# A change to a kernel

A Trainium2 kernel in Tile for eight cores. Each change is traced through the code before it is run; then its result is given, and at the end why.

## The inputs

From the reference program:

~~~python
kernel_name = 'mk_recurrent_d1_jaxref_r8_8102f9'
~~~

The reference program's inputs, by name, type and shape, before any split over the cores:

~~~text
L0_attn_x: bfloat16 [8, 1024, 128]
L0_attn_W_qk: bfloat16 [128, 1024]
L0_attn_b_qk: bfloat16 [1024]
L0_attn_W_v: bfloat16 [128, 512]
L0_attn_b_v: bfloat16 [512]
L0_attn_W_out: bfloat16 [512, 128]
L0_attn_b_out: bfloat16 [128]
L0_attn_ln_gamma: bfloat16 [128]
L0_attn_ln_beta: bfloat16 [128]
L0_ffn_Wg: bfloat16 [8, 128]
L0_ffn_W1: bfloat16 [8, 256, 128]
L0_ffn_b1: bfloat16 [8, 256]
L0_ffn_W2: bfloat16 [8, 256, 128]
L0_ffn_b2: bfloat16 [8, 256]
L0_ffn_W3: bfloat16 [8, 128, 256]
L0_ffn_b3: bfloat16 [8, 128]
~~~

## The kernel

This version passes the check below.

~~~python
from concourse import mybir
import concourse.bass as bass
BF = mybir.dt.bfloat16
F32 = mybir.dt.float32
U32 = mybir.dt.uint32
I32 = mybir.dt.int32
AF = mybir.ActivationFunctionType
ALU = mybir.AluOpType
AX = mybir.AxisListType
P = 128
NT = 8
H = 8
NE = 8
CAP = 384
NSLOT = NE * CAP
EPS = 1e-5
SHIFT = 40.0
RS2 = 2 ** -0.5
BURST = 26
def input_shard_spec():
    return {"L0_attn_x": (("core_a", "core_b", "hbm"), None, None)}
def kernel(tc, ins, outs):
    body(tc, ins, outs)
def body(tc, ins, outs):
    nc = tc.nc
    out = outs[0]
    x = ins["L0_attn_x"]
    V, A, G, T, SP = nc.vector, nc.scalar, nc.gpsimd, nc.tensor, nc.sync
    with tc.sbuf_pool(name="c", bufs=1) as c, tc.sbuf_pool(name="w", bufs=2) as w, \
            tc.tile_pool(name="dr", bufs=1, space=bass.MemoryType.DRAM) as dr, \
            tc.psum_pool(name="ps_s", bufs=2) as ps_s, tc.psum_pool(name="ps_o", bufs=2) as ps_o, \
            tc.psum_pool(name="ps_m", bufs=2) as ps_m:
        y_t = {}
        def mt(shape, dt, name):
            while len(lag) >= (1 if y_t else 2):
                lag.pop(0)()
            return ps_m.tile(shape, dt, name=name, tag="m")
        bad = c.tile([1, 1], I32, name="bad")
        region = tc.manual_schedule()
        region.__enter__()
        x_sb = c.tile([P, NT, P], BF, name="x_sb")
        xv = x[0, :, :].rearrange("(p t) d -> p t d", p=P)
        SP.dma_start(out=x_sb[:, 0:4, :], in_=xv[:, 0:4, :])
        SP.dma_start(out=x_sb[:, 4:8, :], in_=xv[:, 4:8, :])
        wqk = c.tile([P, 1024], BF, name="wqk")
        SP.dma_start(out=wqk[:], in_=ins["L0_attn_W_qk"][:, :])
        wg_n = c.tile([NE, P], BF, name="wg_n")
        SP.dma_start(out=wg_n[:], in_=ins["L0_ffn_Wg"][:, :])
        bqk = c.tile([4, 256], BF, name="bqk")
        SP.dma_start(out=bqk[:], in_=ins["L0_attn_b_qk"][:].rearrange("(c f) -> c f", c=4))
        wv = c.tile([P, 512], BF, name="wv")
        SP.dma_start(out=wv[:], in_=ins["L0_attn_W_v"][:, :])
        A.preload_act_table(AF.Sqrt)
        ident = c.tile([P, P], BF, name="ident")
        G.memset(ident[:], 0.0)
        G.affine_select(out=ident[:], in_=ident[:], pattern=[[-1, P]], compare_op=ALU.not_equal,
                        fill=1.0, base=0, channel_multiplier=1)
        zer = c.tile([P, 3 * P], BF, name="zer")
        V.memset(zer[:], 0.0)
        epst = c.tile([P, 1], F32, name="epst")
        V.memset(epst[:], EPS)
        xg_d = dr.tile([NSLOT, P], BF, name="xg_d")
        eo_d = dr.tile([NSLOT, P], BF, name="eo_d")
        SP.dma_start(out=xg_d[:, :].rearrange("(p a r) h -> p a (r h)", p=P, a=8),
                     in_=zer[:].unsqueeze(1).to_broadcast([P, 8, 3 * P]))
        w1T = c.tile([P, 1, 2048], BF, name="w1T")
        w2T = c.tile([P, 1, 2048], BF, name="w2T")
        w3T = c.tile([P, 2, 1024], BF, name="w3T")
        SP.dma_start_transpose(out=w1T[:], in_=ins["L0_ffn_W1"][:, :, :].rearrange("e f h -> (e f) h"))
        SP.dma_start_transpose(out=w2T[:], in_=ins["L0_ffn_W2"][:, :, :].rearrange("e f h -> (e f) h"))
        b1n = c.tile([NE, 256], BF, name="b1n")
        SP.dma_start(out=b1n[:], in_=ins["L0_ffn_b1"][:, :])
        b2n = c.tile([NE, 256], BF, name="b2n")
        SP.dma_start(out=b2n[:], in_=ins["L0_ffn_b2"][:, :])
        wo = c.tile([P, 4, P], BF, name="wo")
        SP.dma_start(out=wo[:], in_=ins["L0_attn_W_out"][:, :].rearrange("(c p) h -> p c h", p=P))
        SP.dma_start_transpose(out=w3T[:], in_=ins["L0_ffn_W3"][:, :, :].rearrange("e h f -> (e h) f"))
        bvn = c.tile([4, P], BF, name="bvn")
        SP.dma_start(out=bvn[:], in_=ins["L0_attn_b_v"][:].rearrange("(c f) -> c f", c=4))
        bo = c.tile([1, P], BF, name="bo")
        SP.dma_start(out=bo[:], in_=ins["L0_attn_b_out"][:].rearrange("(o h) -> o h", o=1))
        bet = c.tile([P, P], BF, name="bet")
        SP.dma_start(out=bet[:], in_=ins["L0_attn_ln_beta"][:].rearrange("(o h) -> o h", o=1).broadcast_to([P, P]))
        b3b = c.tile([P, NE * P], BF, name="b3b")
        SP.dma_start(out=b3b[:], in_=ins["L0_ffn_b3"][:, :].rearrange("(o e) h -> o (e h)", o=1).broadcast_to([P, NE * P]))
        gam = c.tile([P, P], BF, name="gam")
        SP.dma_start(out=gam[:], in_=ins["L0_attn_ln_gamma"][:].rearrange("(o h) -> o h", o=1).broadcast_to([P, P]))
        iotaE = c.tile([P, 2, NT, NE], U32, name="iotaE")
        G.iota(iotaE[:], pattern=[[0, 2 * NT], [1, NE]], base=0, channel_multiplier=0)
        eC = c.tile([P, NT, NE], F32, name="eC")
        G.iota(eC[:], pattern=[[0, NT], [CAP, NE]], base=0, channel_multiplier=0, allow_small_or_imprecise_dtypes=True)
        onesP = c.tile([P, P], BF, name="onesP")
        G.memset(onesP[:], 1.0)
        lst = c.tile([P, P], BF, name="lst")
        G.affine_select(out=lst[:], in_=onesP[:], pattern=[[1, P]], compare_op=ALU.is_gt,
                        fill=0.0, base=0, channel_multiplier=-1)
        st = c.tile([P, NT, 3], F32, name="st")
        rstd = c.tile([P, NT], F32, name="rstd")
        xn = c.tile([P, NT, P], BF, name="xn")
        xnT = c.tile([P, NT * P], BF, name="xnT")
        xT = c.tile([P, NT * P], BF, name="xT")
        def stats(pr):
            V.bn_stats(out=st[:, 2 * pr:2 * pr + 2, :].rearrange("p a b -> p (a b)"),
                       in_=x_sb[:, 2 * pr:2 * pr + 2, :].rearrange("p t d -> p d t"))
        sd = c.tile([P, NT], F32, name="sd")
        def sdev(hf):
            sl = slice(4 * hf, 4 * hf + 4)
            A.activation(out=sd[:, sl], in_=st[:, sl, 2], func=AF.Sqrt, bias=epst[:], scale=1.0 / P)
        def recip(hf):
            sl = slice(4 * hf, 4 * hf + 4)
            V.reciprocal(out=rstd[:, sl], in_=sd[:, sl])
        units_on = []
        def warm(n, cols=384):
            ps = ps_o.tile([P, 1, 512], F32, name="o", tag="o") if units_on else ps_s.tile([P, 2, 512], F32, name="s", tag="s")
            for _ in range(n):
                T.matmul(ps[:, 0, 0:cols], zer[:, 0:P], zer[:, 0:cols], start=True, stop=True)
        def norm_x(eng, t):
            eng.tensor_scalar(out=xn[:, t, :], in0=x_sb[:, t, :], scalar1=st[:, t, 1:2], scalar2=rstd[:, t:t + 1],
                              op0=ALU.subtract, op1=ALU.mult)
        lag = []
        hold = [False]
        def evict_later(f):
            if hold[0]:
                lag.append(f)
            else:
                f()
        def flush():
            while lag:
                lag.pop(0)()
        def trans(dst, srcs, name, pool=None):
            n = len(srcs)
            tp = mt([P, 512], BF, name) if pool is None else pool.tile([P, 2048], BF, name="s", tag="s")
            for i, s in enumerate(srcs):
                T.transpose(tp[:, i * P:(i + 1) * P], s, ident[:])
            evict_later(lambda: V.tensor_copy(out=dst, in_=tp[:, 0:n * P]))
        qT = [c.tile([P, 1024], BF, name=f"qT{i}") for i in range(4)]
        kT = [c.tile([P, 1024], BF, name=f"kT{i}") for i in range(4)]
        vA = c.tile([P, NT, H, 65], BF, name="vA")
        wqk_v = wqk[:].rearrange("p (c f j) -> p c f j", c=4, j=2)
        bqf = c.tile([P, 2, 4], F32, name="bqf")
        def proj(i, j, hf, eng="v"):
            ps = mt([P, 512], F32, "pj")
            T.matmul(ps[:], wqk_v[:, i, :, j], xnT[:, hf * 512:(hf + 1) * 512], start=True, stop=True)
            dst = (qT if j == 0 else kT)[i][:, hf * 512:(hf + 1) * 512]
            evict_later(lambda: V.tensor_scalar(out=dst, in0=ps[:], scalar1=bqf[:, j, i:i + 1], scalar2=None, op0=ALU.add))
        def proj_v(t):
            ps = mt([P, 512], F32, "pv_")
            T.matmul(ps[:], xnT[:, t * P:(t + 1) * P], wv[:], start=True, stop=True)
            evict_later(lambda: V.tensor_copy(out=vA[:, t, :, 0:64], in_=ps[:].rearrange("p (h d) -> p h d", h=H)))
        units = []
        blks = []
        for (i, t0, nt) in [(0, 0, 4), (0, 4, 4), (1, 0, 4), (1, 4, 4), (2, 0, 4), (3, 0, 4), (2, 4, 2), (3, 4, 2),
                            (2, 6, 2), (3, 6, 2)]:
            kpu = 4 // nt
            b = len(blks)
            blks.append((i, t0, nt, len(units), 8 // kpu))
            for u in range(8 // kpu):
                units.append((i, t0, nt, [u * kpu + k for k in range(kpu)], b, u))
        NU = len(units)
        s_tiles, p_tiles = {}, {}
        emitted = set()
        def S(u):
            emitted.add(u)
            i, t0, nt, kts, b, _ = units[u]
            Q = nt * P
            s = ps_s.tile([P, 2, 512], F32, name="s", tag="s")
            for k, kt in enumerate(kts):
                for a in range(2):
                    T.matmul(s[:, a, k * Q:(k + 1) * Q], kT[i][a * 64:(a + 1) * 64, kt * P:(kt + 1) * P],
                             qT[i][a * 64:(a + 1) * 64, t0 * P:(t0 + nt) * P], start=True, stop=True)
            s_tiles[u] = s
        def E(u):
            pt = w.tile([P, 2, 512], BF, name="pt", tag="pt", bufs=16)
            A.activation(out=pt[:], in_=s_tiles.pop(u)[:], func=AF.Exp, scale=0.125, bias=-SHIFT)
            p_tiles[u] = pt
        o_tiles = {}
        oT = [c.tile([P, 1024], BF, name=f"oT{i}") for i in range(4)]
        rcall = c.tile([P, 2, 4, NT], F32, name="rcall")
        def PV(*us):
            for a in range(2):
                for u in us:
                    i, t0, nt, kts, b, k0 = units[u]
                    Q = nt * P
                    one = nt <= 2
                    if b not in o_tiles:
                        o_tiles[b] = [ps_o.tile([P, 512], F32, name="o", tag="o") for _ in range(1 if one else 2)]
                    pt = p_tiles[u]
                    o = o_tiles[b][0 if one else a]
                    for k, kt in enumerate(kts):
                        for j in range(nt):
                            off = ((a * nt + j) if one else j) * 65
                            T.matmul(o[:, off:off + 65], pt[:, a, k * Q + j * P:k * Q + (j + 1) * P], vA[:, kt, 2 * i + a, :],
                                     start=(kt == 0 and j == 0 and (a == 0 or not one)), stop=(kt == NT - 1 and j == nt - 1 and (a == 1 or not one)))
            for u in us:
                p_tiles.pop(u)
        on_t = {}
        dma_blks = (0, 1, 2, 3)
        def onorm(b):
            for f in onorm_ops(b):
                f()
        def onorm_ops(b):
            ops = []
            i, t0, nt, _, _ = blks[b]
            on = w.tile([P, nt, 2, 64], BF, name="on", tag="on")
            ob = o_tiles.pop(b)
            na = 2 // len(ob)
            for n, o in enumerate(ob):
                ov = o[:, 0:na * nt * 65].rearrange("p (a j d) -> p a j d", a=na, j=nt)
                rc = rcall[:, n * na:(n + 1) * na, i, t0:t0 + nt]
                ops.append(lambda ov=ov, rc=rc: V.reciprocal(out=rc, in_=ov[:, :, :, 64]))
                ops.append(lambda n=n, ov=ov, rc=rc: V.tensor_tensor(
                    out=on[:, :, n * na:(n + 1) * na, :].rearrange("p j a d -> p a j d"), in0=ov[:, :, :, 0:64],
                    in1=rc.unsqueeze(3).to_broadcast([P, na, nt, 64]), op=ALU.mult))
            on_t[b] = on
            return ops
        def otrans(b, pool=None):
            i, t0, nt, _, _ = blks[b]
            on = on_t.pop(b)
            if b in dma_blks:
                for j in range(nt):
                    SP.dma_start_transpose(out=oT[i][:, (t0 + j) * P:(t0 + j + 1) * P].unsqueeze(1), in_=on[:, j, :, :].rearrange("p a d -> p (a d)"))
                return
            trans(oT[i][:, t0 * P:(t0 + nt) * P], [on[:, j, :, :].rearrange("p a d -> p (a d)") for j in range(nt)], "tpo", pool)
        wgT = c.tile([P, 2 * NE], BF, name="wgT")
        slot = c.tile([P, 2, NT], U32, name="slot")
        w12 = c.tile([P, 2, NT], F32, name="w12")
        gt = {}
        def g_wg(part):
            if part == 0:
                gt["sm"] = c.tile([NE, 1], F32, name="wgs")
                V.tensor_reduce(out=gt["sm"][:], in_=wg_n[:], op=ALU.add, axis=AX.X)
            elif part == 1:
                gt["nm"] = c.tile([NE, 1], F32, name="wgm")
                V.tensor_scalar(out=gt["nm"][:], in0=gt["sm"][:], scalar1=1.0 / P, scalar2=None, op0=ALU.mult)
            else:
                nm = gt["nm"]
                hl = c.tile([NE, 2, P], BF, name="wghl")
                V.tensor_scalar(out=hl[:, 0, :], in0=wg_n[:], scalar1=nm[:], scalar2=None, op0=ALU.subtract)
                V.scalar_tensor_tensor(out=hl[:, 1, :], in0=wg_n[:], scalar=nm[:], in1=hl[:, 0, :], op0=ALU.subtract, op1=ALU.subtract)
                gt["hl"] = hl
        def biasT():
            tp = mt([P, 512], BF, "tpg")
            bv = bqk[:].rearrange("c (f j) -> c f j", j=2)
            for j in range(2):
                T.transpose(tp[:, 4 * j:4 * j + 4], bv[:, :, j], ident[0:4, 0:4])
            V.tensor_copy(out=bqf[:], in_=tp[:, 0:8].rearrange("p (j c) -> p j c", j=2))
        def g_wgT():
            tp = mt([P, 512], BF, "tpg")
            for j in range(2):
                T.transpose(tp[:, 8 * j:8 + 8 * j], gt["hl"][:, j, :], ident[0:8, 0:8])
            V.tensor_copy(out=wgT[:], in_=tp[:, 0:16])
        def g_logits():
            lp = mt([P, NT, NE], F32, "lp")
            for t in range(NT):
                for j in range(2):
                    T.matmul(lp[:, t, :], xT[:, t * P:(t + 1) * P], wgT[:, j * NE:(j + 1) * NE], start=(j == 0), stop=(j == 1))
            lg = c.tile([P, NT, NE], F32, name="lg")
            V.tensor_copy(out=lg[:], in_=lp[:])
            gt["lg"] = lg
        def g_top():
            m8 = c.tile([P, NT, 8], F32, name="m8")
            for t in range(NT):
                V.max(out=m8[:, t, :], in_=gt["lg"][:, t, :])
            gt["m8"] = m8
        def g_idx():
            i8 = c.tile([P, NT, 8], U32, name="i8")
            gt["i8"] = i8
            for t in range(NT):
                V.max_index(out=i8[:, t, :], in_max=gt["m8"][:, t, :], in_values=gt["lg"][:, t, :])
        def g_mask():
            mk = c.tile([P, 2, NT, NE], BF, name="mk")
            V.tensor_tensor(out=mk[:], in0=iotaE[:], op=ALU.is_equal,
                            in1=gt["i8"][:, :, 0:2].rearrange("p t k -> p k t").unsqueeze(3).to_broadcast([P, 2, NT, NE]))
            gt["mk"] = mk
        def g_sum():
            mk = gt["mk"]
            M = c.tile([P, NT, NE], BF, name="M")
            V.tensor_tensor(out=M[:], in0=mk[:, 0, :, :], in1=mk[:, 1, :, :], op=ALU.add)
            gt["M"] = M
        def g_pos():
            M = gt["M"]
            pp = mt([P, NT, NE], F32, "pp")
            T.matmul(pp[:, :, :], lst[:], M[:, :, :], start=True, stop=False)
            for dd in range(1, NT):
                T.matmul(pp[:, dd:NT, :], onesP[:], M[:, 0:NT - dd, :], start=False, stop=(dd == NT - 1))
            posC = c.tile([P, NT, NE], F32, name="posC")
            V.tensor_tensor(out=posC[:], in0=pp[:], in1=eC[:], op=ALU.add)
            gt["posC"] = posC
        def g_slot1():
            ms = c.tile([P, 2, NT, NE], F32, name="ms")
            V.tensor_tensor(out=ms[:], in0=gt["posC"][:].unsqueeze(1).to_broadcast([P, 2, NT, NE]), in1=gt["mk"][:], op=ALU.mult)
            gt["ms"] = ms
        def g_slot2():
            slf = c.tile([P, 2, NT], F32, name="slf")
            V.tensor_reduce(out=slf[:], in_=gt["ms"][:], op=ALU.add, axis=AX.X)
            V.tensor_copy(out=slot[:], in_=slf[:])
        def pop1():
            if lag:
                lag.pop(0)()
        scat = []
        def g_scatter():
            for t in range(NT):
                for k in range(2):
                    ins_ = G.indirect_dma_start(out=xg_d[:, :], out_offset=bass.IndirectOffsetOnAxis(ap=slot[:, k, t:t + 1], axis=0),
                                                in_=xn[:, t, :], in_offset=None, oob_is_err=False)
                    if scat:
                        tc.declare_no_dep(ins_.ins, group="scat", reason="scatters write disjoint rows")
                    ins_ = ins_.ins
                    tc.add_to_no_dep_group("scat", ins_)
                    scat.append(ins_)
        gd = c.tile([P, NT], F32, name="gd")
        gw = c.tile([P, NT], F32, name="gw")
        def g_w1():
            V.tensor_tensor(out=gd[:], in0=gt["m8"][:, :, 0], in1=gt["m8"][:, :, 1], op=ALU.subtract)
            V.tensor_tensor(out=gd[:], in0=gd[:], in1=rstd[:], op=ALU.mult)
        def g_w2():
            A.activation(out=gw[:], in_=gd[:], func=AF.Tanh, scale=0.5)
        okt = c.tile([P, 2], F32, name="okt")
        def check_counts():
            pm = w.tile([P, NT, NE], F32, name="pm")
            mx = w.tile([P, 1], F32, name="pmx")
            V.tensor_tensor(out=pm[:], in0=gt["posC"][:], in1=eC[:], op=ALU.subtract)
            V.tensor_tensor(out=pm[:], in0=pm[:], in1=gt["M"][:], op=ALU.mult)
            V.tensor_reduce(out=mx[:], in_=pm[:].rearrange("p t e -> p (t e)"), op=ALU.max, axis=AX.X)
            V.tensor_scalar(out=okt[:, 0:1], in0=mx[:], scalar1=CAP - 0.5, scalar2=None, op0=ALU.is_lt)
        okr = c.tile([P, 8 * NT], F32, name="okr")
        def check_sums(part):
            rc = rcall[:].rearrange("p a i t -> p (a i t)")
            if part == 0:
                V.tensor_scalar(out=okr[:], in0=rc, scalar1=1e25, scalar2=okt[:, 0:1], op0=ALU.is_le, op1=ALU.mult)
            elif part == 1:
                V.scalar_tensor_tensor(out=okr[:], in0=rc, scalar=1e-30, in1=okr[:], op0=ALU.is_ge, op1=ALU.mult)
            else:
                V.tensor_reduce(out=gt["r", 6][:, 2 * P:2 * P + 1], in_=okr[:], op=ALU.min, axis=AX.X)
        def g_weights():
            for k in range(2):
                V.tensor_scalar(out=w12[:, k, :], in0=gw[:], scalar1=0.5 - k, scalar2=0.5, op0=ALU.mult, op1=ALU.add)
        bT = c.tile([P, 2, 2, NE], F32, name="bT")
        cst = c.tile([P, P], BF, name="cst")
        G.memset(cst[:], 0.0)
        xgT = c.tile([P, NE, CAP], BF, name="xgT")
        sg, hTs = {}, {}
        def consts():
            tp = mt([P, 512], BF, "tpc")
            for k, bn in enumerate((b1n, b2n)):
                bv = bn[:].rearrange("e (c f) -> e f c", c=2)
                for cc in range(2):
                    o = (k * 2 + cc) * 8
                    T.transpose(tp[:, o:o + 8], bv[:, :, cc], ident[0:8, 0:8])
            T.transpose(tp[:, 32:36], bvn[:], ident[0:4, 0:4])
            V.tensor_copy(out=bT[:].rearrange("p k c e -> p (k c e)"), in_=tp[:, 0:32])
            bvb = c.tile([P, 4], BF, name="bvb")
            V.tensor_copy(out=bvb[:], in_=tp[:, 32:36])
            gt["bvb"] = bvb
        def consts2():
            cp = mt([1, P], F32, "cp")
            for i in range(4):
                T.matmul(cp[:], gt["bvb"][:, i:i + 1], wo[:, i, :], start=(i == 0), stop=(i == 3))
            V.tensor_tensor(out=cst[0:1, :], in0=cp[:], in1=bo[:], op=ALU.add)
        def xload():
            for q in range(4):
                ld = SP.dma_start_transpose(out=xgT[:, 2 * q:2 * q + 2, :].rearrange("p a b -> p (a b)").unsqueeze(1),
                                            in_=xg_d[2 * q * CAP:(2 * q + 2) * CAP, :])
                for si in scat:
                    tc.add_manual_dep(ld.ins, si.name,
                                      mybir.DependencyInfo(mybir.DependencyClass.Sync, mybir.DependencyReason.DATA), reason="all scattered rows")
        def silu(e):
            g = ps_s.tile([P, 2, 512], F32, name="s", tag="s")
            sg[e] = w.tile([P, 2, CAP], BF, name="sg", tag="sg", bufs=8)
            for fc in range(2):
                T.matmul(g[:, fc, 0:CAP], w1T[:, 0, (2 * e + fc) * P:(2 * e + fc + 1) * P], xgT[:, e, :], start=True, stop=True)
            for fc in range(2):
                A.activation(out=sg[e][:, fc, :], in_=g[:, fc, 0:CAP], func=AF.Silu, bias=bT[:, 0, fc, e:e + 1], scale=1.0)
        def vhalf(e, fc):
            if fc == 0:
                hTs[e] = w.tile([P, 2, CAP], BF, name="hT", tag="hT", bufs=8)
            v = mt([P, CAP], F32, "v")[:]
            n = 2 * e + fc
            T.matmul(v, w2T[:, 0, n * P:(n + 1) * P], xgT[:, e, :], start=True, stop=True)
            V.scalar_tensor_tensor(out=hTs[e][:, fc, :], in0=v, scalar=bT[:, 1, fc, e:e + 1], in1=sg[e][:, fc, :], op0=ALU.add, op1=ALU.mult)
        def eout(e):
            flush()
            eo = mt([P, 3, P], F32, "eo")
            for j in range(3):
                for fc in range(2):
                    T.matmul(eo[:, j, :], hTs[e][:, fc, j * P:(j + 1) * P], w3T[:, fc, e * P:(e + 1) * P], start=(fc == 0), stop=(fc == 1))
            eos = w.tile([P, 3, P], BF, name="eos", tag="eos", bufs=3)
            V.tensor_tensor(out=eos[:], in0=eo[:], in1=b3b[:, e * P:(e + 1) * P].unsqueeze(1).to_broadcast([P, 3, P]), op=ALU.add)
            SP.dma_start(out=eo_d[e * CAP:(e + 1) * CAP, :].rearrange("(j p) h -> p j h", p=P), in_=eos[:])
        G2 = c.tile([P, NT, P], F32, name="G2")
        U2 = c.tile([P, NT, P], F32, name="U2")
        bx = c.tile([P, NT, P], F32, name="bx")
        eg = c.tile([P, NT, 2, P], BF, name="eg")
        mo = c.tile([P, NT, P], F32, name="mo")
        def gather():
            for t in range(NT):
                for k in range(2):
                    G.indirect_dma_start(out=eg[:, t, k, :], out_offset=None, in_=eo_d[:, :],
                                         in_offset=bass.IndirectOffsetOnAxis(ap=slot[:, k, t:t + 1], axis=0), oob_is_err=False)
        def comb_ops(t):
            return [lambda: V.tensor_scalar(out=mo[:, t, :], in0=eg[:, t, 0, :], scalar1=w12[:, 0, t:t + 1], scalar2=None, op0=ALU.mult),
                    lambda: V.scalar_tensor_tensor(out=mo[:, t, :], in0=eg[:, t, 1, :], scalar=w12[:, 1, t:t + 1], in1=mo[:, t, :],
                                                   op0=ALU.mult, op1=ALU.add)]
        def comb(t):
            for f in comb_ops(t):
                f()
        def weave(a, b):
            while a or b:
                if a:
                    a.pop(0)()
                if b:
                    b.pop(0)()
        gamc = c.tile([P, P], F32, name="gamc")
        gth = c.tile([P, NT, P], F32, name="gth")
        gz = c.tile([P, NT, P], F32, name="gz")
        def z0(t0, nt):
            sl = slice(t0, t0 + nt)
            A.activation(out=gth[:, sl, :], in_=mo[:, sl, :], func=AF.Tanh, scale=0.5)
        def z2(t0, nt):
            sl = slice(t0, t0 + nt)
            V.scalar_tensor_tensor(out=gz[:, sl, :], in0=gth[:, sl, :], scalar=1.0, in1=mo[:, sl, :], op0=ALU.add, op1=ALU.mult)
        def z3(t0, nt, eng):
            sl = slice(t0, t0 + nt)
            eng.tensor_tensor(out=U2[:, sl, :], in0=gz[:, sl, :], in1=bx[:, sl, :], op=ALU.mult)
        def z4(t0, nt, eng):
            sl = slice(t0, t0 + nt)
            eng.tensor_tensor(out=G2[:, sl, :], in0=gz[:, sl, :], in1=gamc[:].unsqueeze(1).to_broadcast([P, nt, P]), op=ALU.mult)
        def z5(t0, nt, eng):
            sl = slice(t0, t0 + nt)
            eng.tensor_tensor(out=U2[:, sl, :], in0=U2[:, sl, :], in1=x_sb[:, sl, :], op=ALU.add)
        def ymm(t0, nt, j, pairs=range(4)):
            if t0 not in y_t:
                y_t[t0] = mt([P, nt, P], F32, "y")
            y = y_t[t0]
            sl = slice((t0 + j) * P, (t0 + j + 1) * P)
            if 0 in pairs:
                T.matmul(y[:, j, :], onesP[:], cst[:], start=(j == 0), stop=False)
            for i in pairs:
                T.matmul(y[:, j, :], oT[i][:, sl], wo[:, i, :], start=False, stop=(i == 3 and j == nt - 1))
        def ostat(t0, nt):
            y = y_t[t0]
            if ("o", t0) not in gt:
                gt["o", t0] = (c.tile([P, nt, 3], F32, name=f"st2_{t0}"), c.tile([P, nt], F32, name=f"rs2_{t0}"))
            st2, rs2 = gt["o", t0]
            if nt == 1:
                s6 = c.tile([P, 6], F32, name=f"s6_{t0}")
                V.bn_stats(out=s6[:], in_=y[:, 0, :])
                V.bn_aggr(out=st2[:, 0, 1:3], in_=s6[:])
            else:
                for j in range(0, nt, 2):
                    V.bn_stats(out=st2[:, j:j + 2, :].rearrange("p a b -> p (a b)"), in_=y[:, j:j + 2, :].rearrange("p t d -> p d t"))
        def newton_ops(t0, nt, eng):
            st2, y = gt["o", t0]
            if ("nw", t0) not in gt:
                gt["nw", t0] = (c.tile([P, nt], F32, name=f"ve2_{t0}"), c.tile([P, nt], F32, name=f"nwa_{t0}"))
            v, a = gt["nw", t0]
            ops = [lambda: eng.tensor_scalar(out=v[:], in0=st2[:, :, 2], scalar1=1.0 / P, scalar2=EPS, op0=ALU.mult, op1=ALU.add),
                   lambda: eng.tensor_scalar(out=y[:].bitcast(I32), in0=v[:].bitcast(I32), scalar1=-0.5, scalar2=1597463007.0,
                                             op0=ALU.mult, op1=ALU.add)]
            for _ in range(2):
                ops += [lambda: eng.tensor_tensor(out=a[:], in0=y[:], in1=y[:], op=ALU.mult),
                        lambda: eng.scalar_tensor_tensor(out=a[:], in0=a[:], scalar=-0.5, in1=v[:], op0=ALU.mult, op1=ALU.mult),
                        lambda: eng.scalar_tensor_tensor(out=y[:], in0=a[:], scalar=1.5, in1=y[:], op0=ALU.add, op1=ALU.mult)]
            return ops
        def onewton(t0, nt, eng):
            weave(newton_ops(t0, nt, eng), [])
        def osqrt(t0):
            st2, rs2 = gt["o", t0]
            A.activation(out=rs2[:], in_=st2[:, :, 2], func=AF.Sqrt, bias=epst[:], scale=1.0 / P)
        def orecip(t0):
            rs2 = gt["o", t0][1]
            V.reciprocal(out=rs2[:], in_=rs2[:])
        tmps = {}
        SENDS = [0, 2, 4, 6]
        def make_res():
            for t0 in SENDS:
                pad = 2 if t0 == 6 else 0
                gt["r", t0] = c.tile([P, 2 * P + pad], BF, name=f"res{t0}")
                gt["e", t0] = c.tile([P, 8, 2 * P + pad], BF, name=f"every{t0}")
            G.memset(gt["r", 6][:, 2 * P:], 0.0)
        def otmp(t0, j):
            if (t0, j) not in tmps:
                tmps[t0, j] = tmp = w.tile([P, P], F32, name="tmp", tag="tmp", bufs=4)
                V.scalar_tensor_tensor(out=tmp[:], in0=y_t[t0][:, j, :], scalar=gt["o", t0][0][:, j, 1:2], in1=G2[:, t0 + j, :], op0=ALU.subtract, op1=ALU.mult)
        def ofin(t0, nt, j):
            st2, rs2 = gt["o", t0]
            res, col = gt["r", t0 + j - j % 2], (j % 2) * P
            otmp(t0, j)
            tmp = tmps.pop((t0, j))
            V.scalar_tensor_tensor(out=res[:, col:col + P], in0=tmp[:], scalar=rs2[:, j:j + 1], in1=U2[:, t0 + j, :], op0=ALU.mult, op1=ALU.add)
            if j == nt - 1:
                y_t.pop(t0)
        def collective():
            return tc.collective(replica_groups=[list(range(8))], shared_outs=[gt["e", t0][:] for t0 in SENDS], sems=len(SENDS))
        def osend(cc, t0):
            every, recv = gt["e", t0], cc.sems[t0 // 2]
            gt["inc", t0] = cc.remote_dma_broadcast_einops(every[:], gt["r", t0][:], remote_sem=recv, repeat="R p f -> S p R f")
        def oarrive(cc, t0):
            cc.wait_inc(cc.sems[t0 // 2], gt["inc", t0], acquire=[gt["e", t0][:]])
        def ostore(t0):
            SP.dma_start(out=out[:, :, :].rearrange("r (p t) h -> p r (t h)", p=P)[:, :, t0 * P:(t0 + 2) * P], in_=gt["e", t0][:, :, 0:2 * P])
        outblk = [(0, 4), (4, 2), (6, 2)]
        def slow():
            for t in range(NT):
                for i in range(4):
                    on = w.tile([P, 2, 64], BF, name="fon", tag="fon")
                    for a in range(2):
                        r = slice(a * 64, (a + 1) * 64)
                        s = ps_s.tile([P, 2, 512], F32, name="s", tag="s")
                        for k in range(2):
                            T.matmul(s[:, k, :], qT[i][r, t * P:(t + 1) * P], kT[i][r, k * 512:(k + 1) * 512], start=True, stop=True)
                        nb = w.tile([P, 1], F32, name="fnb", tag="fnb")
                        V.tensor_reduce(out=nb[:], in_=s[:].rearrange("p a b -> p (a b)"), op=ALU.max, axis=AX.X)
                        V.tensor_scalar(out=nb[:], in0=nb[:], scalar1=-0.125, scalar2=None, op0=ALU.mult)
                        pe = w.tile([P, 2, 512], BF, name="pt", tag="pt", bufs=16)
                        A.activation(out=pe[:], in_=s[:], func=AF.Exp, scale=0.125, bias=nb[:])
                        tp = ps_o.tile([P, 1024], BF, name="o", tag="o")
                        for k in range(NT):
                            T.transpose(tp[:, k * P:(k + 1) * P], pe[:].rearrange("p a b -> p (a b)")[:, k * P:(k + 1) * P], ident[:])
                        pT = w.tile([P, 2, 512], BF, name="pt", tag="pt", bufs=16)
                        pv = pT[:].rearrange("p a b -> p (a b)")
                        V.tensor_copy(out=pv, in_=tp[:])
                        o = mt([P, 65], F32, "fo")
                        for k in range(NT):
                            T.matmul(o[:], pv[:, k * P:(k + 1) * P], vA[:, k, 2 * i + a, :], start=(k == 0), stop=(k == NT - 1))
                        rc = w.tile([P, 1], F32, name="frc", tag="frc")
                        V.reciprocal(out=rc[:], in_=o[:, 64:65])
                        V.tensor_scalar(out=on[:, a, :], in0=o[:, 0:64], scalar1=rc[:], scalar2=None, op0=ALU.mult)
                    tq = mt([P, 512], BF, "ftp")
                    T.transpose(tq[:, 0:P], on[:].rearrange("p a d -> p (a d)"), ident[:])
                    V.tensor_copy(out=oT[i][:, t * P:(t + 1) * P], in_=tq[:, 0:P])
            cb = gz[:].rearrange("p t h -> p (t h)")[:, 0:2 * NT * NE].rearrange("p (k t e) -> p k t e", k=2, t=NT)
            for k in range(2):
                V.tensor_tensor(out=cb[:, k, :, :], in0=gt["mk"][:, k, :, :], in1=w12[:, k, :].unsqueeze(2).to_broadcast([P, NT, NE]), op=ALU.mult)
            V.tensor_tensor(out=cb[:, 0, :, :], in0=cb[:, 0, :, :], in1=cb[:, 1, :, :], op=ALU.add)
            V.memset(mo[:], 0.0)
            for e in range(NE):
                for hf in range(2):
                    sl = slice(hf * 512, (hf + 1) * 512)
                    g = ps_s.tile([P, 2, 512], F32, name="s", tag="s")
                    ge = w.tile([P, 2, 512], BF, name="pt", tag="pt", bufs=16)
                    h = w.tile([P, 2, 512], BF, name="pt", tag="pt", bufs=16)
                    for fc in range(2):
                        n = slice((2 * e + fc) * P, (2 * e + fc + 1) * P)
                        T.matmul(g[:, fc, :], w1T[:, 0, n], xnT[:, sl], start=True, stop=True)
                        A.activation(out=ge[:, fc, :], in_=g[:, fc, :], func=AF.Silu, bias=bT[:, 0, fc, e:e + 1], scale=1.0)
                        v = mt([P, 512], F32, "fv")
                        T.matmul(v[:], w2T[:, 0, n], xnT[:, sl], start=True, stop=True)
                        V.scalar_tensor_tensor(out=h[:, fc, :], in0=v[:], scalar=bT[:, 1, fc, e:e + 1], in1=ge[:, fc, :], op0=ALU.add, op1=ALU.mult)
                    for j in range(4):
                        t = hf * 4 + j
                        eo = mt([P, P], F32, "feo")
                        for fc in range(2):
                            T.matmul(eo[:], h[:, fc, j * P:(j + 1) * P], w3T[:, fc, e * P:(e + 1) * P], start=(fc == 0), stop=(fc == 1))
                        tm = w.tile([P, P], F32, name="ftm", tag="ftm")
                        V.tensor_tensor(out=tm[:], in0=eo[:], in1=b3b[:, e * P:(e + 1) * P], op=ALU.add)
                        V.scalar_tensor_tensor(out=mo[:, t, :], in0=tm[:], scalar=cb[:, 0, t, e:e + 1], in1=mo[:, t, :], op0=ALU.mult, op1=ALU.add)
            z0(0, NT)
            z2(0, NT)
            for z in (z3, z4, z5):
                z(0, NT, V)
            for (t0, nt) in outblk:
                for j in range(nt):
                    ymm(t0, nt, j)
                ostat(t0, nt)
                onewton(t0, nt, V)
                for j in range(nt):
                    ofin(t0, nt, j)
            with collective() as cc:
                for t0 in SENDS:
                    osend(cc, t0)
                for t0 in SENDS:
                    oarrive(cc, t0)
            for t0 in SENDS:
                ostore(t0)
        def fast():
            xs = [x_sb[:, t, :] for t in range(NT)]
            xns = [xn[:, t, :] for t in range(NT)]
            warm(6)
            raw = [ps_o.tile([P, 1024], BF, name="o", tag="o") for _ in range(2)]
            for t in range(4):
                T.transpose(raw[0][:, t * P:(t + 1) * P], xs[t], ident[:])
            stats(0)
            stats(1)
            sdev(0)
            A.activation(out=xT[:, 0:512], in_=raw[0][:, 0:512], func=AF.Copy)
            warm(3, 256)
            for t in range(4, 8):
                T.transpose(raw[1][:, (t - 4) * P:(t - 3) * P], xs[t], ident[:])
            warm(2, 256)
            stats(2)
            recip(0)
            stats(3)
            sdev(1)
            A.preload_act_table(AF.Exp)
            norm_x(G, 3)
            for t in range(3):
                norm_x(V, t)
            recip(1)
            norm_x(G, 7)
            norm_x(G, 6)
            tpn = mt([P, 512], BF, "tpn")
            for t in range(4):
                T.transpose(tpn[:, t * P:(t + 1) * P], xns[t], ident[:])
            V.tensor_copy(out=xnT[:, 0:512], in_=tpn[:])
            biasT()
            warm(4, 256)
            norm_x(V, 4)
            norm_x(V, 5)
            kq = [ps_s.tile([P, 2, 512], F32, name="s", tag="s") for _ in range(2)]
            T.matmul(kq[0][:, 0, 0:P], wqk_v[:, 0, :, 1], xnT[:, 0:P], start=True, stop=True)
            q0 = mt([P, 512], F32, "pj")
            T.matmul(q0[:, 0:256], wqk_v[:, 0, :, 0], xnT[:, 0:256], start=True, stop=True)
            T.matmul(kq[1][:, 0, 0:256], wqk_v[:, 0, :, 0], xnT[:, 256:512], start=True, stop=True)
            A.activation(out=kT[0][:, 0:P], in_=kq[0][:, 0, 0:P], func=AF.Identity, bias=bqf[:, 1, 0:1], scale=1.0)
            A.activation(out=qT[0][:, 256:512], in_=kq[1][:, 0, 0:256], func=AF.Identity, bias=bqf[:, 0, 0:1], scale=1.0)
            V.tensor_scalar(out=qT[0][:, 0:256], in0=q0[:, 0:256], scalar1=bqf[:, 0, 0:1], scalar2=None, op0=ALU.add)
            A.activation(out=xT[:, 512:1024], in_=raw[1][:, 0:512], func=AF.Copy)
            kr = mt([P, 384], F32, "pj")
            T.matmul(kr[:], wqk_v[:, 0, :, 1], xnT[:, P:512], start=True, stop=True)
            V.tensor_scalar(out=kT[0][:, P:512], in0=kr[:], scalar1=bqf[:, 1, 0:1], scalar2=None, op0=ALU.add)
            S(0)
            tpn = mt([P, 512], BF, "tpn")
            for t in range(4, 8):
                T.transpose(tpn[:, (t - 4) * P:(t - 3) * P], xns[t], ident[:])
            V.tensor_copy(out=xnT[:, 512:1024], in_=tpn[:])
            for part in range(3):
                g_wg(part)
            G.memset(vA[:, :, :, 64:65], 1.0)
            F = {}
            units_on.append(1)
            def at(u, *fs):
                F.setdefault(u, []).extend(fs)
            at(0, lambda: proj(0, 1, 1), lambda: S(2), g_wgT, lambda: warm(2, 256))
            at(1, g_logits, lambda: warm(3, 256))
            at(2, lambda: proj(0, 0, 1), g_top, g_idx)
            at(3, g_mask, lambda: proj_v(0), g_sum)
            at(4, g_pos, pop1, g_slot1, g_slot2, g_scatter)
            at(5, lambda: proj_v(1))
            for k in range(2, 8):
                at(4 + k, lambda k=k: proj_v(k))
            at(12, lambda: proj(1, 1, 0))
            at(13, lambda: proj(1, 0, 0))
            at(14, g_w1, consts)
            at(16, g_w2)
            at(17, lambda: proj(1, 1, 1))
            at(19, g_weights)
            at(20, xload)
            at(21, lambda: proj(1, 0, 1))
            def burst():
                vs = [(e, fc) for e in range(NE) for fc in range(2)]
                def some(n):
                    for _ in range(n):
                        vhalf(*vs.pop(0))
                for e in range(NE):
                    silu(e)
                    if e == NE - 1:
                        S(BURST + 1)
                    some([0, 2, 2, 1, 2, 2, 1, 2][e])
                S(BURST + 2)
                for u in (22, 23):
                    PV(u)
                    some(1)
                return [lambda: (some(1), eout(0)), lambda: (some(1), eout(1))] + [lambda e=e: eout(e) for e in range(2, NE)]
            at(23, lambda: proj(2, 1, 0))
            at(25, lambda: proj(2, 0, 0))
            at(22, lambda: proj(2, 1, 1))
            at(36, lambda: proj(3, 1, 0))
            at(37, lambda: proj(3, 0, 0))
            at(15, consts2)
            at(41, lambda: proj(3, 1, 1))
            at(43, lambda: proj(2, 0, 1))
            at(44, lambda: proj(3, 0, 1))
            at(19, check_counts)
            at(30, lambda: G.tensor_tensor(out=bx[:], in0=xn[:], in1=bet[:].unsqueeze(1).to_broadcast([P, NT, P]), op=ALU.add),
               lambda: G.tensor_scalar(out=bx[:], in0=bx[:], scalar1=0.5 * RS2, scalar2=None, op0=ALU.mult),
               lambda: G.tensor_scalar(out=gamc[:], in0=gam[:], scalar1=0.5 * RS2, scalar2=None, op0=ALU.mult))
            at(35, gather)
            for t in range(4):
                at(43 + t, lambda t=t: comb(t))
            at(49, lambda: comb(4))
            at(50, lambda: comb(5))
            at(48, lambda: z0(0, 4))
            at(49, lambda: z2(0, 4))
            at(50, lambda: [f(0, 4, G) for f in (z3, z5)])
            at(52, lambda: ostat(0, 4), lambda: weave(newton_ops(0, 4, V), onorm_ops(6) + [lambda: z4(0, 2, V), lambda: z4(2, 2, V)] + comb_ops(6) + comb_ops(7)))
            at(53, lambda: z0(4, 2))
            at(56, lambda: z0(6, 2))
            pvs = {}
            for b, (i, t0, nt, u0, n) in enumerate(blks):
                for k in range(n):
                    if b < 6:
                        s_ = [[6, 7, 8, 9, 10, 11, 12, 13], [16, 16, 17, 18, 18, 19, 20, 20],
                              [22, 22, 23, 24, 24, 25, BURST, BURST], [35, 35, 36, 36, 37, 37, 38, 38],
                              [40, 40, 41, 41, 42, 42, 43, 43], [45, 45, 46, 46, 47, 47, 48, 48]][b][k]
                    elif b == len(blks) - 1:
                        s_ = u0 + k + 1
                    else:
                        s_ = u0 + k + 1
                    s_ = max(s_, u0 + k + 1)
                    if s_ != BURST:
                        pvs.setdefault(s_, []).append(u0 + k)
                last = s_
                if b < len(blks) - 1:
                    at(last + (1 if b == 0 else 7 if b == 2 else 0), lambda b=b: b in (6, 7, 8) or onorm(b))
                    at(last + {1: 1, 2: 9, 3: 1, 7: 1, 8: 99}.get(b, 2), lambda b=b: otrans(b))
            for j in range(4):
                at(47 + j, lambda j=j: ymm(0, 4, j, range(3)))
                at(51, lambda j=j: ymm(0, 4, j, range(3, 4)))
            cx = []
            at(40, make_res)
            def enter():
                gt["cx"] = collective()
                cx.append(gt["cx"].__enter__())
            for j in (0, 2):
                at(53 + 3 * (j // 2), lambda j=j: [f(*g) for f, g in ((otmp, (0, j)), (otmp, (0, j + 1)), (ofin, (0, 4, j)), (ofin, (0, 4, j + 1)))])
            at(53, enter)
            for j in range(2):
                at(63, lambda j=j: ymm(6, 2, j, range(2)))
            at(54, lambda: osend(cx[0], 0))
            at(56, lambda: osend(cx[0], 2))
            at(56, lambda: z2(4, 2), lambda: [f(4, 2, G) for f in (z3, z4, z5)])
            for pairs in (range(3), range(3, 4)):
                for j in range(2):
                    at(58, lambda j=j, pairs=pairs: ymm(4, 2, j, pairs))
            at(58, lambda: oarrive(cx[0], 0), lambda: ostore(0), lambda: oarrive(cx[0], 2), lambda: ostore(2))
            at(58, lambda: ostat(4, 2), lambda: z2(6, 2), lambda: [f(6, 2, G) for f in (z3, z4, z5)])
            at(60, lambda: weave(newton_ops(4, 2, V), [lambda: None] * 2 + onorm_ops(8)), lambda: otmp(4, 0), lambda: otmp(4, 1),
               lambda: ofin(4, 2, 0), lambda: ofin(4, 2, 1), lambda: osend(cx[0], 4))
            first = {b[3] + b[4]: [lambda n=n: onorm(n)] for n, b in enumerate(blks) if n == 7}
            first.update({u: [lambda u=u: S(u + 2)] for u in [58]})
            ahead = {u: [lambda u=u: S(u + 2)] for u in [*range(1, 10), *range(27, 35)]}
            seq = []
            for u in range(NU):
                if u + 1 < NU and u + 1 not in emitted and u != BURST:
                    S(u + 1)
                E(u)
                for f in ahead.get(u, []):
                    f()
                PV(*pvs.get(u, []))
                hold[0] = u < 58
                flush()
                for f in first.get(u, []) + F.get(u, []):
                    f()
                if u == BURST:
                    flush()
                    hold[0] = False
                    seq = burst()
                elif seq:
                    seq.pop(0)()
            A.preload_act_table(AF.Sqrt)
            PV(*pvs.get(NU, []))
            hold[0] = True
            otrans(8)
            onorm(len(blks) - 1)
            flush()
            check_sums(0)
            otrans(len(blks) - 1, ps_s)
            for j in range(2):
                ymm(6, 2, j, range(2, 3))
            flush()
            hold[0] = False
            check_sums(1)
            check_sums(2)
            for j in range(2):
                ymm(6, 2, j, range(3, 4))
            ostat(6, 2)
            osqrt(6)
            otmp(6, 0)
            otmp(6, 1)
            orecip(6)
            ofin(6, 2, 0)
            ofin(6, 2, 1)
            osend(cx[0], 6)
            oarrive(cx[0], 4)
            oarrive(cx[0], 6)
            gt["cx"].__exit__(None, None, None)
            ostore(4)
            ostore(6)
            okm = c.tile([P, 1], BF, name="okm")
            V.tensor_reduce(out=okm[:], in_=gt["e", 6][:, :, 2 * P], op=ALU.min, axis=AX.X)
            fp = mt([1, 1], F32, "fp")
            T.matmul(fp[:], okm[:], onesP[:, 0:1], start=True, stop=True)
            V.tensor_scalar(out=bad[:], in0=fp[:], scalar1=P - 0.5, scalar2=None, op0=ALU.is_lt)
        fast()
        region.__exit__(None, None, None)
        flag = nc.values_load(bad[0:1, 0:1], min_val=0, max_val=1)
        with tc.If(flag != 0):
            slow()
~~~

## The check

Each version is built for the chip and then run in the instruction-level simulator with its race detector on. The run must end, and the outputs must be finite and agree with the reference within bounds. A version can fail by a data race, a semaphore race, a deadlock, NaN or inf, wrong values, a read of memory that it has not written, or a refusal by the build. The simulator fills memory that was never written with NaN and refuses most reads of bytes that still belong to an earlier tile. Tile gives a tile its slot at its first write; tiles of one tag take their slots in the order in which the code first writes them, while other ready work may be reordered; a deadlock over slots is found when the kernel is built.

## Change 1, to the kernel above

~~~diff
--- before.py
+++ after.py
@@ -657,10 +657,14 @@
                     if e == NE - 1:
                         S(BURST + 1)
                     some([0, 2, 2, 1, 2, 2, 1, 2][e])
+                    if e == 0:
+                        onorm(2)
+                    if e in (3, 6):
+                        PV(24 if e == 3 else 25)
                 S(BURST + 2)
-                for u in (22, 23):
-                    PV(u)
-                    some(1)
+                some(1)
+                PV(26)
+                some(1)
                 return [lambda: (some(1), eout(0)), lambda: (some(1), eout(1))] + [lambda e=e: eout(e) for e in range(2, NE)]
             at(23, lambda: proj(2, 1, 0))
             at(25, lambda: proj(2, 0, 0))
@@ -691,19 +695,19 @@
                 for k in range(n):
                     if b < 6:
                         s_ = [[6, 7, 8, 9, 10, 11, 12, 13], [16, 16, 17, 18, 18, 19, 20, 20],
-                              [22, 22, 23, 24, 24, 25, BURST, BURST], [35, 35, 36, 36, 37, 37, 38, 38],
-                              [40, 40, 41, 41, 42, 42, 43, 43], [45, 45, 46, 46, 47, 47, 48, 48]][b][k]
+                              [22, 22, 23, 24, 24, 25, 26, 26], [BURST, BURST, BURST, 30, 32, 34, 35, 36],
+                              [37, 38, 38, 39, 40, 40, 41, 41], [42, 43, 43, 44, 45, 46, 47, 48]][b][k]
                     elif b == len(blks) - 1:
                         s_ = u0 + k + 1
                     else:
                         s_ = u0 + k + 1
                     s_ = max(s_, u0 + k + 1)
-                    if s_ != BURST:
+                    if b != 3 or k > 2:
                         pvs.setdefault(s_, []).append(u0 + k)
                 last = s_
                 if b < len(blks) - 1:
-                    at(last + (1 if b == 0 else 7 if b == 2 else 0), lambda b=b: b in (6, 7, 8) or onorm(b))
-                    at(last + {1: 1, 2: 9, 3: 1, 7: 1, 8: 99}.get(b, 2), lambda b=b: otrans(b))
+                    at(last + (1 if b == 0 else 0), lambda b=b: b in (2, 6, 7, 8) or onorm(b))
+                    at(last + {1: 1, 2: 10, 3: 2, 7: 1, 8: 99}.get(b, 2), lambda b=b: otrans(b))
             for j in range(4):
                 at(47 + j, lambda j=j: ymm(0, 4, j, range(3)))
                 at(51, lambda j=j: ymm(0, 4, j, range(3, 4)))
@@ -729,7 +733,7 @@
                lambda: ofin(4, 2, 0), lambda: ofin(4, 2, 1), lambda: osend(cx[0], 4))
             first = {b[3] + b[4]: [lambda n=n: onorm(n)] for n, b in enumerate(blks) if n == 7}
             first.update({u: [lambda u=u: S(u + 2)] for u in [58]})
-            ahead = {u: [lambda u=u: S(u + 2)] for u in [*range(1, 10), *range(27, 35)]}
+            ahead = {u: [lambda u=u: S(u + 2)] for u in [*range(1, 14), *range(27, 37)]}
             seq = []
             for u in range(NU):
                 if u + 1 < NU and u + 1 not in emitted and u != BURST:
~~~

### Trace

1. The diff, in order.
 - Burst loop: after `silu(0)` adds `onorm(2)` (reads two "o" banks, writes `rcall`, a tile of tag "on"). At e = 3 and 6 adds `PV(24)` and `PV(25)` (they write block 3's "o" tiles).
 - Burst tail: `PV(22)`, `PV(23)` leave; `PV(26)` sits between two `some(1)`.
 - PV table: rows 3 to 5 get new steps, row 2 has 26 written for `BURST`, and the skip becomes `if b != 3 or k > 2`.
 - `onorm` and `otrans` steps: block 2 leaves the onorm list; block 2's otrans is at last + 10, block 3's at last + 2.
 - `ahead`: ranges become 1..13 and 27..36 (tag "s", 2 slots).

2. Blocks from the list: b0 = units 0-7, b1 = 8-15, b2 = 16-23, b3 = 24-31, b4 = 32-39, b5 = 40-47, b6 = 48-51, b7 = 52-55, b8 = 56-59, b9 = 60-63. After `s_ = max(s_, u0 + k + 1)` the steps are:
 - b2: 22, 22, 23, 24, 24, 25, 26, 26.
 - b3: 26, 26, 27 (all skipped), then 30, 32, 34, 35, 36 for units 27 to 31.
 - b4: 37, 38, 38, 39, 40, 40, 41, 41.
 - b5: 42, 43, 43, 44, 45, 46, 47, 48.
 Is any unit multiplied twice or never? Units 22 and 23 used to be skipped for the burst and now go to `pvs[26]`. Units 24, 25, 26 are skipped and named in the burst. Units 27 on are in `pvs`. Each occurs once.

3. Does each PV find its exponentials? At u = 26 the order is E(26), `PV(22, 23)`, `flush()`, F[26], `burst()`. So `p_tiles[24]`, `[25]` and `[26]` exist inside the burst. Unit 27 at 30, unit 31 at 36 and unit 47 at 48 all follow their E. The `max` line guarantees this for the table entries, and E(26) at the same step covers the one unit whose PV comes before u0+k+1 = 27.

4. "o" slots: `ps_o` has 2, and b0 to b5 take both. Can `PV(24)` find them free? Block 2's last writer is `PV(22, 23)` at step 26, with `stop` at kt = 7 for unit 23. Then `onorm(2)` at e = 0 issues two reciprocals and two multiplies on VectorE. It comes after `some(0)`, so no `vhalf` precedes it on that queue. `PV(24)` comes at e = 3, later in code, so both slots can be released first. No other "o" tile is requested in between, because `warm` runs only in F[0] and F[1] after `units_on`.
 Wait cycle? TensorE at `PV(24)` waits for VectorE's `onorm(2)`, which waits for TensorE's earlier PV(23). The chain ends.

5. The next handovers of the two "o" slots. onorm(3) is at F[36], after PV(31) in the same step, and PV(32) is at 37. onorm(4) is at F[41], after `PV(38, 39)`, and PV(40) is at 42. onorm(5) is at F[48], after PV(47), and PV(48) is at 49. Each onorm is in the code before the next block's first write, and the loop runs PV before F, so each also follows the block's last matmul.

6. Accumulation in the bank. `start=(kt == 0 and j == 0 ...)` is true once per tile, for unit 24, j = 0. As the Trainium skill's PSUM page states, that clears the bank's bits; the other j columns are then overwritten first and added to later. The order of b3 is 24, 25, 26, 27, ..., 31, so kt = 0 is first and kt = 7 last. The burst's matmuls between them go to "s" and "m" tiles, which are other banks (4 + 2 + 2 = 8), so no foreign `start` clears these bits.

7. Does onorm(2) run twice, or otrans(2) without it? F[26] holds `b in (2,6,7,8) or onorm(b)`, which is True for 2 and calls nothing. The burst calls it once and sets `on_t[2]`. otrans(2) is at 26 + 10 = 36 and pops it.

8. Tag "on" has 2 slots (pool `w`, bufs=2). b0's reader is at 15, b1's at 21. b2's tile is written in the burst, b3's at 36, b4's at 41. b4 takes b2's slot, read by the SP transposes at F[36]. b5 at 48 takes b3's slot, read at 38. b6 at 52 takes b4's slot, read at 43. At F[36] otrans(2) is registered before onorm(3), though two slots would hold both anyway.

9. Tag "pt", 16 slots. Live tiles at E(u): at 16, units 8 to 16 make 9; at 22, 16 to 22 make 7; at 30, 27 to 30 make 4; at 36, 31 to 36 make 6. The slots are far from full.

10. Tag "s". With `ahead`, S(u + 2) follows E(u): at u = 10, S(12) takes the slot E(10) has just read, while S(11) holds the other. The last, at u = 13, is S(15). At u = 14, 15 is in `emitted`, so nothing is issued; at 15, S(16). The second range ends with S(38) at 36, and S(39) comes at 38. No other "s" tile is requested in those steps: silu is confined to step 26. In the burst S(27) follows silu(7), and S(28) needs silu(7)'s activations, which are queued on ScalarE before E(27). No slot waits on a later reader.

11. Do the earlier S calls read written operands? S(12) to S(15) read `qT[0]` columns 512 on and `kT[0]` second half, from `proj(0, 0, 1)` at 2 and `proj(0, 1, 1)` at 0. S(37) and S(38) read `kT[2]` second half from `proj(2, 1, 1)` at 22 and `qT[2]` first half from step 25. Lagged evictions are flushed by the next step, and S(37) is issued at 35.

12. Tag "m" and the lag. otrans(4) moves to 43, beside `proj(2, 0, 1)`. The proj leaves one lagged eviction; `mt` lets one stand, so the transpose takes the second slot. The `flush()` at 44 empties both before `proj(3, 0, 1)`. The y tile is requested only at 47. otrans(3) is a DMA and uses no "m" slot. otrans(5) stays at 50.

13. vhalf count: 0+2+2+1+2+2+1+2 = 12, then 1 and 1, then two in the returned lambdas: 16. At e = 3 the fifth is (2, 0), and `sg[2]` exists. `some(1)` after S(28) is (6, 0), with `silu(6)` issued. Each of the 8 eouts pops at 27 to 34, and `gather` is at 35.

14. ymm at 47 to 50 reads `oT[0..2]` columns 0 to 511: oT[1] from SP transposes at 36, oT[2] evicted at 44. `oT[3]` from otrans(5) at 50 is evicted before F[51]. `oT[1]` second half, from 38, is read at 58 and 63. The transposes all issue from SP, a single stream, which the Trainium skill's DMA page permits; the remote sends begin at 54.

15. Weighing. No operand changes shape or engine, and all accesses are to tracked tiles. The riskiest new access is `PV(24)` writing block 3's banks in the burst; `if e == 0: onorm(2)`, ahead of it in code and on VectorE, closes it. The remaining doubt is a stall in the manual order that the printed lines do not show. The forecast is a pass.

Verdict before the run: it passes the check (chance of passing: 90 in 100).

### Result

The version passed the check.

## Why change 1 passed

A near version read memory that it had not written, or went out of bounds:

~~~text
concourse.bass_interp.WorkerFailure: Worker process crashed during simulation: 1 (exit code 1), 2 (exit code 1), 3 (exit code 1), 4 (exit code 1), 5 (exit code 1), 6 (exit code 1), 7 (exit code 1), 8 (exit code 1)
Worker 1 raised RuntimeError: Attempt to read data for sbuf tensor qT1_175 (id: 37) accessed memory that's uninitialized
(The other workers' errors are in this exception's `raised`, and on stderr.)
~~~

From that version to this one:

~~~diff
--- before.py
+++ after.py
@@ -734,5 +734,5 @@
             first = {b[3] + b[4]: [lambda n=n: onorm(n)] for n, b in enumerate(blks) if n == 7}
             first.update({u: [lambda u=u: S(u + 2)] for u in [58]})
-            ahead = {u: [lambda u=u: S(u + 2)] for u in [*range(1, 16), *range(27, 37)]}
+            ahead = {u: [lambda u=u: S(u + 2)] for u in [*range(1, 14), *range(27, 37)]}
             seq = []
             for u in range(NU):
~~~

The place most easily broken is the end of the first `ahead` range. S(16) opens block 2, `(1, 0, 4)`, so it reads `qT[1]` columns 0 to 511. `proj(1, 0, 0)` at step 13 fills them, but with `hold[0]` true its eviction goes into `lag`. In a step the loop runs E(u), then the `ahead` calls, then PV, and only then `flush()`. So that eviction is issued in step 14 after the `ahead` calls.

With `range(1, 14)` the last early call is S(15) at u = 13, which is block 1 and reads `qT[0]` and `kT[0]`. At u = 14 unit 15 is already in `emitted`, so nothing is issued; S(16) comes at the start of u = 15, after that flush.

The near version's `range(1, 16)` calls S(16) at u = 14, ahead of the flush. `kT[1]` was flushed at 13, but `qT[1]` was not written, which fits the message's "qT1_175" and "uninitialized". The deciding rule comes from the code: an S must stand after the flush that issues its operand's eviction. The printed message names the tile but not the reading instruction; that it was S(16) follows from the code.

The trace in hindsight. Step 10 decided it without saying why: "at 15, S(16)" puts the read after step 14's flush. Step 11 checked S(12) to S(15), S(37) and S(38), but not S(16) against `proj(1, 0, 0)`. Its "flushed by the next step" leaves out that the flush stands after that step's `ahead` calls, which is the whole margin. Step 15 therefore named `PV(24)` as the riskiest access; steps 4 and 15 close that one properly with `onorm(2)`.

The pass settles the doubt about a stall in the manual order, for the simulator. Step 14's "the remote sends begin at 54" gives issue order only; whether a peer's write can overlap a transpose on the chip was not run.

To carry over. When a change issues a matmul earlier in a loop that defers PSUM evictions, check for the first unit of each new block that the flush issuing its operand's eviction stands before that call in the order the loop issues them, not merely in the same step.
